# A change to a kernel

A Trainium2 kernel in raw Bass. Each change is traced through the code before it is run; then its result is given, and at the end why.

## The inputs

From the reference program:

~~~python
kernel_name = 'mk_flamingo_gated_d1_seqx_r4_2a2c68'
~~~

The reference program's inputs, by name, type and shape:

~~~text
x: float32 [4, 1024, 256]
ctx_1024: float32 [4, 77, 256]
g_xattn: float32 [1]
g_ffn: float32 [1]
L0_xattn_W_q: float32 [256, 256]
L0_xattn_b_q: float32 [256]
L0_xattn_W_k: float32 [256, 256]
L0_xattn_b_k: float32 [256]
L0_xattn_W_v: float32 [256, 256]
L0_xattn_b_v: float32 [256]
L0_xattn_W_o: float32 [256, 256]
L0_xattn_b_o: float32 [256]
L0_ffn_ln_g: float32 [256]
L0_ffn_ln_b: float32 [256]
L0_ffn_Wr: float32 [256, 7]
L0_ffn_W1: float32 [7, 256, 1024]
L0_ffn_W3: float32 [7, 256, 1024]
L0_ffn_W2: float32 [7, 1024, 256]
L0_ffn_W1s: float32 [256, 1024]
L0_ffn_W3s: float32 [256, 1024]
L0_ffn_W2s: float32 [1024, 256]
~~~

## The kernel

This version passes the check below. Parts that the changes do not touch are left out, as marked.

~~~python
from contextlib import ExitStack
import concourse.bass as bass
import concourse.mybir as mybir
F32 = mybir.dt.float32
F32R = mybir.dt.float32r
I32 = mybir.dt.int32
U32 = mybir.dt.uint32
ALU = mybir.AluOpType
ACT = mybir.ActivationFunctionType
AX = mybir.AxisListType
P = 128
B, S, D = 4, 1024, 256
SK = 77
H, DH = 16, 16
FF = 1024
E = 7
# ... lines 17 to 19 left out
N = 512
TT = N // P
NB = T // N
KD = D // P
NF = FF // P
NPAIR = H // 2
NG = H // 4
RT = 122
NR = CAP // RT
HALF = CAP // 2
NTT = T // P
NSL = E * NR
WCOLS = KD * FF
# ... lines 33 to 41 stand in the diff
TABLE_AT = 4
NSTEP0 = WCOLS // PIECE
MAX_HEADS = ((0, 6), (6, 12), (12, 16))
class Turn:
# ... lines 46 to 48 left out
    def at(self, n):
        return isinstance(self.n, int) and self.n == n
    def next(self):
# ... lines 52 to 69 stand in the diff
    nxt("transpose_x")
    do("attention_hi", b)
    up(1)
# ... lines 73 to 78 stand in the diff
    nxt("maxima", 0)
    up(3)
# ... lines 81 to 89 left out
    nxt("maxima", 2)
    down(4)
    down(5)
# ... lines 93 to 107 stand in the diff
        do("up", e, n)
    def down(n, e=f):
        do("down", e, n)
# ... lines 111 to 151 left out
    do("shared_out", b)
def token_blocks(eng, steps):
    def do(step, *args):
# ... lines 155 to 168 stand in the diff
    period(do, Turn(NB // 2 - 2, 1))
    period(do, Turn(NB // 2 - 1, 0))
    last_period(do, end)
# ... lines 172 to 185 left out
        self.eng, self.sem, self.base, self.k = eng, sem, base, 0
# ... lines 187 to 191 left out
def build(nc, a, out):
# ... lines 193 to 208 left out
    W0 = ar(0, 2, 3, WCOLS)
    W1_ = ar(48, 2, 3, WCOLS)
# ... lines 211 to 217 stand in the diff
    hTs = [ar(130, 2, KD, N), ar(106, 2, KD, N)]
    gT = ar(114, 2, RING, N)
    ctx_s = ar(114, 2, KD, B * SK)
    k_s = ar(119, 2, KD, B * SK)
    xe = [ar(130, 2, KD, CAP), ar(96, 2, KD, CAP)]
    wrs = sb("router_split", [P, KD, 2 * E], F32R)
    mtr = sb("row_max_T", [H, N], F32R)
# ... lines 225 to 234 left out
    xb = [af(0, TT, D), af(4, TT, D)]
    prob = [af(8, 2, N), af(12, 2, N)]
    vst = af(16, 2, 2, 4, P)
    vall = af(24, B, D)
    x1 = [af(28, TT, D), af(32, TT, D)]
    zb = af(36, TT, D)
    att = zb.rearrange("p a b -> p (a b)").rearrange("p (k n) -> p k n", k=KD)
# ... lines 242 to 249 left out
    watt_stage = af(8, 4, 2 * D)
    sh_stage = [af(32, WCOLS // 2), af(40, WCOLS // 2), gf.rearrange("p a n -> p (a n)")]
    ctx_f = af(36, KD, B, SK)
    ident = sb("ident", [P, P])
# ... lines 254 to 256 left out
    lgs = sb("logits_T", [2 * E, N])
    tbo = sb("gated_bias_o", [P, D])
    bvb = sb("bias_v", [SK, D])
    bq = sb("bias_q", [P, KD])
    bk = sb("bias_k", [P, KD])
    lng = sb("ln_gain", [P, KD])
    lnb = sb("ln_bias", [P, KD])
    wrf = sb("router_raw", [P, KD, E])
    gx = sb("gate_x", [P, 1])
    gy = sb("gate_f", [P, 1])
    tgx = sb("tanh_gate_x", [P, 1])
    tgf = sb("tanh_gate_f", [P, 1])
    passed = sb("all_set", [P, 1])
# ... lines 270 to 274 left out
    mx = sb("row_max", [P, TT, H])
# ... lines 276 to 281 left out
    bank = [ctx.enter_context(nc.psum_tensor(f"bank{j}", [P, 512], F32)) for j in range(8)]
    kscr = nc.dram_tensor("k_scratch", (2, D, B * SK), F32).ap()
    zscr = nc.dram_tensor("z_scratch", (T, D), F32).ap()
    at = {}
# ... lines 286 to 290 left out
        at[region_kb] = off + n
# ... lines 292 to 303 left out
    r_steps = rt(24, NR)
# ... lines 305 to 311 stand in the diff
    scores_ready exp_done pv_done recip_done attn_done ah_ready al_ready oproj_ready x1_ready mv2_ready rstd2_pre rstd2_ready
    z_ready z_stored zT_ready hh_ready hf_ready hl_ready lg_ready lgs_ready lgT_ready lg_done
# ... lines 314 to 317 left out
    sig = {n: sem(n) for n in names}
    stage_loaded = [sig["stage_loaded0"], sig["stage_loaded1"]]
    shared_loaded = [sig[f"shared_loaded{j}"] for j in range(3)]
    x_loaded = [sig["x_loaded0"], sig["x_loaded1"]]
    out_stored = [sig["out_stored0"], sig["out_stored1"]]
    x_rows = a["x"].rearrange("b s d -> (b s) d").rearrange("(n t p) d -> n p t d", t=TT, p=P)
# ... lines 324 to 332 left out
           a["L0_ffn_W2s"].rearrange("(k p) d -> p k d", p=P)]
# ... lines 334 to 372 stand in the diff
            m, part = h // 2, h % 2
            kk = wsv[m].shape[1] // 2
            sp.dma_start(sh_stage[h % 3].rearrange("p (k f) -> p k f", k=kk), wsv[m][:, part * kk:(part + 1) * kk])\
# ... lines 376 to 384 stand in the diff
                sp.wait_ge(sig["zeros_ready"], 1)
# ... lines 386 to 392 stand in the diff
                    for w in range(2):
                        sp.dma_start(kst[base + 16 * w:base + 16 * w + 16, :, w, :].bitcast(F32), ks[part, w, :, :, bt, :])\
# ... lines 395 to 406 stand in the diff
                sp.dma_start(qst[96:112, r0:r1, :].bitcast(F32),
                             mtr[:, :].bitcast(F32).unsqueeze(1).broadcast_to([H, r1 - r0, N])).then_inc(loaded, 16)
        def store_z(b):
            sp.wait_ge(sig["z_ready"], (b.n + 1) * TT)
            sp.dma_start(z_rows[b.n], zb).then_inc(sig["z_stored"], 16)
            if not (b.at(NB - 2) or b.at(NB - 1)):
                sp.dma_start(xb[b.c], x_rows[b.n + 2]).then_inc(x_loaded[b.c], 16)
        def store_out(b):
# ... lines 415 to 418 left out
        def load_weights(e):
            for j in range(3):
                sp.wait_ge(sig["wsplit_lo"], (e.n * 3 + 3 + j) * NSTEP0)
                buf, _ = matrix(e, j)
                sp.dma_start(stage[buf].rearrange("p (k f) -> p k f", k=wv[j].shape[2]), wv[j][e.n])\
                  .then_inc(stage_loaded[buf], 16)
        def expert(e):
            if not e.at(E - 1):
                load_weights(e.next())
        def first_weights(b):
# ... lines 429 to 436 stand in the diff
        sp.wait_ge(sig["scattered"], 16 * NR * E)
    @block.gpsimd
    def _(pool):
        st = Steps(pool, sig["pool_const"], 0)
        def do(ins):
            st.did(ins)
            st.wait()
        pool.sem_inc(sig["ye_free"], 1)
        do(pool.memset(ident[:, :], 0.0))
# ... lines 446 to 456 stand in the diff
                              pattern=[[1, P]], channel_multiplier=-1))
        do(pool.memset(vst[0:SK], 0.0))
# ... lines 459 to 466 stand in the diff
            apart(pool)
            pool.tensor_scalar(vs[0][:, :], mv[0][:, :, 1], EPS, None, ALU.add).then_inc(sig["rstd_pre"], 1)
# ... lines 469 to 471 left out
            pool.wait_ge(sig["tbo_ready"], 1)
            for t in range(TT):
                pool.tensor_tensor(xb[b.c][:, t], xb[b.c][:, t], tbo[:, :], ALU.add).then_inc(sig["xb_ready"], 1)
# ... lines 475 to 484 stand in the diff
                        src = vall[0:SK, b.i, :].rearrange("t (g w j d) -> t g w j d", g=2, w=2, j=4)[:, :, par, j, :]
                        pool.tensor_copy(vst[0:SK, :, par, j, val_at(par, j):val_at(par, j) + DH], src)\
                            .then_inc(sig["vst_ready"], 1)
                        pool.wait_ge(sig["vst_ready"], b.i * 8 + par * 4 + j + 1)
        def norm2(b):
# ... lines 490 to 527 left out
        def gather(n):
            pool.wait_ge(sig["gather_idx"], n)
            apart(pool)
            for t in range(NR):
                pool.indirect_dma_start(xg[0:RT, t, :], None, zscr,
                                        bass.IndirectOffsetOnAxis(ap=gidx[0:RT, t:t + 1].bitcast(U32), axis=0))\
# ... lines 534 to 540 stand in the diff
        def expert(e):
            if not e.at(E - 1):
                pool.wait_ge(sig["xeT_ready"], (e.n + 1) * 2 * KD)
                gather(e.n + 2)
            for half in range(2):
                pool.wait_ge(sig["acc_done"], T // P + (e.n * 2 + half + 1) * (NR // 2))
                apart(pool)
                for t in range(half * NR // 2, (half + 1) * NR // 2):
                    pool.indirect_dma_start(out2, bass.IndirectOffsetOnAxis(ap=sidx[e.c][0:RT, t:t + 1].bitcast(U32), axis=0),
                                            ye[0:RT, t, :], None, bounds_check=T - 1, oob_is_err=False,
                                            compute_op=ALU.add).then_inc(sig["scattered"], 16)
            pool.wait_ge(sig["scattered"], (e.n + 1) * NR * 16)
            pool.sem_inc(sig["ye_free"], 1)
# ... lines 554 to 580 stand in the diff
                act.copy(xT[:, 0, k], bank[6 + k][:, :]).then_inc(sig["xh_ready"], 1)
# ... lines 582 to 592 stand in the diff
                act.wait_ge(sig["pv_done"], b.n * NPAIR + p - 1)
            for w in range(2):
                last = act.activation(prob[p % 2][0:SK, w], bank[2 * (p % 2) + w][0:SK, :], ACT.Exp, scale=DH ** -0.5)
            last.then_inc(sig["exp_done"], 1)
        def first_scores(b):
            for p in range(2):
                exps(b, p)
# ... lines 600 to 610 stand in the diff
                act.activation(hTs[b.c][:, 0, k], bank[3 + k][:, :], ACT.Identity, bias=lnb[:, k:k + 1],
                               scale=lng[:, k:k + 1]).then_inc(sig["hh_ready"], 1)
        def logits(b):
            act.wait_ge(sig["lg_ready"], b.n + 1)
            act.copy(lgs[:, :], bank[5][0:2 * E, :]).then_inc(sig["lgs_ready"], 1)
# ... lines 616 to 618 left out
        def up(b, f):
# ... lines 620 to 649 left out
        def place(k):
            if k == 1:
                first_pieces(3)
        def store_last(b):
            if b.at(NB - 1):
                act.wait_ge(sig["acc_done"], NB * TT)
                act.dma_start(out_rows[b.n], x1[b.c]).then_inc(out_stored[b.c], 16)
# ... lines 657 to 666 stand in the diff
            for n in range(2 * NF + 1):
                if n < 2 * NF:
                    act.wait_ge(sig["a_ready"], base + n + 1)
                    if n >= 2:
                        act.wait_ge(sig["gmul_done"], base + n - 1)
                    act.activation(sil[n % 2][:, 0:HALF], bank[2 * (n % 2)][:, 0:HALF], ACT.Silu)\
                       .then_inc(sig["sil_done"], 1)
                if n >= 1:
                    act.wait_ge(sig["gmul_done"], base + n)
                    act.copy(gT[:, 0, (n - 1) % RING, 0:HALF], gf[:, (n - 1) % 2, 0:HALF]).then_inc(sig["gh_ready"], 1)
                if not e.at(E - 1) and n < NPIECE:
                    split_piece(e.next(), n)
                if not e.at(E - 1) and n in XT_AT:
                    xe_hi(e.next(), XT_AT.index(n))
# ... lines 681 to 714 stand in the diff
            st.wait()
            apart(dve)
            for t in range(TT):
                last = dve.bn_aggr(mv[which][:, t], stt[which][:, t])
# ... lines 719 to 721 left out
        def norm(b):
# ... lines 723 to 733 left out
        def transpose_x(b):
            for k in range(KD):
                dve.wait_ge(sig["xh_ready"], b.n * KD + k + 1)
                dve.tensor_tensor(xT[:, 1, k], bank[6 + k][:, :], xT[:, 0, k].bitcast(F32), ALU.subtract)\
                   .then_inc(sig["xl_ready"], 1)
# ... lines 739 to 746 stand in the diff
            for j, (h0, h1) in enumerate(MAX_HEADS):
                last = dve.tensor_reduce(mx[:, t, h0:h1],
                                         bank[3 + j][:, 0:(h1 - h0) * SK].rearrange("p (h t) -> p h t", t=SK), AX.X, ALU.max)
            last.then_inc(sig["m_done"], 1)
        def scores(b):
            dve.wait_ge(sig["z_stored"], b.n * 16)
            for g in range(NG):
                dve.wait_ge(sig["pv_done"], b.n * NPAIR + 2 * g + 2)
                dve.wait_ge(sig["hl_ready"], b.n * KD)
                dve.wait_ge(sig["attn_done"], b.n * NG + g)
                va, dn = (slice(0, 64), slice(64, 128)) if g % 2 == 0 else (slice(64, 128), slice(0, 64))
                dve.reciprocal(rc[va, :], bank[4 + g % 2][dn, :]).then_inc(sig["recip_done"], 1)
# ... lines 759 to 764 stand in the diff
            dve.wait_ge(out_stored[b.c], b.i * 16 + 16 * b.c)
            for t in range(TT):
                dve.wait_ge(sig["oproj_ready"], b.n * TT + t + 1)
                dve.scalar_tensor_tensor(out=x1[b.c][:, t], in0=bank[3 + t % 3][:, 0:D], scalar=tgx[:, 0:1],
                                         in1=xb[b.c][:, t], op0=ALU.mult, op1=ALU.add).then_inc(sig["x1_ready"], 1)
            dve.wait_ge(sig["x1_ready"], (b.n + 1) * TT)
# ... lines 771 to 773 left out
        def norm2(b):
# ... lines 775 to 815 left out
        def do(ins):
            rst.did(ins)
            rst.wait()
# ... lines 819 to 892 left out
        def xe_lo(e, g):
            k, half = g % KD, g // KD
            cols = slice(half * HALF, (half + 1) * HALF)
# ... lines 896 to 901 left out
            dve.tensor_tensor(xe[e.c][:, 1, k, cols], hf[:, 0:HALF], xe[e.c][:, 0, k, cols].bitcast(F32), ALU.subtract)\
               .then_inc(sig["xe_lo"], 1)
# ... lines 904 to 913 stand in the diff
            dve.tensor_copy(gw[e.c][0:RT, :], tabw[0:RT, bass.ds(e.n * NR, NR)]).then_inc(sig["gw_ready"], 1)
        def split_piece(e, n):
            m, j = n // 4, n % 4
            buf, _ = matrix(e, m)
            dve.wait_ge(sig["wsplit_hi"], e.n * NPIECE + 4 * NSTEP0 + n + 1)
            w = W1_ if e.c == 0 else W0
            cols = slice(j * PIECE, (j + 1) * PIECE)
# ... lines 921 to 959 left out
    def _(pe):
        def three(o, lhs, rhs, first, last):
# ... lines 962 to 985 stand in the diff
                        pe.wait_ge(sig["xn_ready"], b.n * TT + t + 1)
                    mm = pe.transpose(bank[6 + k][:, t * P:(t + 1) * P], xn[:, t, k * P:(k + 1) * P], ident[:, :])
# ... lines 988 to 994 stand in the diff
                    mm = three(bank[4 + m][:, :], [wat[:, j, 0, k, m * P:(m + 1) * P] for j in range(2)],
                               [xT[:, j, k] for j in range(2)], k == 0, k == KD - 1)
# ... lines 997 to 1024 stand in the diff
            pe.wait_ge(sig["exp_done"], b.n * NPAIR + p + 1)
            for w in range(2):
                h = 2 * p + w
                g, j = h // 4, h % 4
                mm = pe.matmul(bank[4 + g % 2][:, :], vst[0:SK, g // 2, g % 2, j, :], prob[p % 2][0:SK, w],
                               start=(j == 0), stop=(j == 3))
# ... lines 1031 to 1047 stand in the diff
                pe.wait_ge(sig["exp_done"], b.n * NPAIR + p - 1)
                pair_scores(b, p)
                pv(b, p - 1)
# ... lines 1051 to 1061 stand in the diff
            if not b.at(NB - 1):
                pe.wait_ge(sig["m_done"], (b.n + 1) * TT + 1)
            for k in range(KD):
                for t in range(TT):
                    if k == 0:
                        pe.wait_ge(sig["z_ready"], b.n * TT + t + 1)
                    mm = pe.transpose(bank[3 + k][:, t * P:(t + 1) * P], zb[:, t, k * P:(k + 1) * P], ident[:, :])
                mm.then_inc(sig["zT_ready"], 1)
        def logits(b):
# ... lines 1071 to 1073 left out
            for k in range(KD):
                for j in range(2):
                    mm = pe.matmul(bank[5][0:2 * E, :], wrs[:, k, :], hTs[b.c][:, j, k], start=(k + j == 0),
                                   stop=(k + j == 2))
            mm.then_inc(sig["lg_ready"], 1)
        def logits_T(b):
            pe.wait_ge(sig["lgs_ready"], b.n + 1)
            apart(pe)
            for t in range(TT):
                mm = pe.transpose(bank[3][:, 16 * t:16 * t + 2 * E], lgs[:, t * P:(t + 1) * P], ident[0:2 * E, 0:2 * E])
            mm.then_inc(sig["lgT_ready"], 1)
        def up(b, f):
            if b.at(0) and f == 0:
                pe.wait_ge(sig["wsplit_lo"], 4 * NSTEP0)
            for w, ready in ((0, sig["a_ready"]), (1, sig["b_ready"])):
# ... lines 1089 to 1092 left out
                for k in range(KD):
                    mm = three(bank[(2 * f + w) % 3][:, :],
# ... lines 1095 to 1097 left out
        def down(b, f):
            pe.wait_ge(sig["gl_ready"], b.n * NF + f + 1)
            for t in range(TT):
                o = bank[6 + t // 2][:, t % 2 * D:t % 2 * D + D]
                lhs = [gT[:, j, f % RING, t * P:(t + 1) * P] for j in range(2)]
                rhs = [W0[:, j, 2, f * D:(f + 1) * D] for j in range(2)]
                pe.matmul(o, lhs[0], rhs[0], start=(f == 0 and t % 2 == 0), stop=False, skip_group_check=True)
                pe.matmul(o, lhs[0], rhs[1], start=False, stop=False, skip_group_check=True)
                mm = pe.matmul(o, lhs[1], rhs[0], start=False, stop=(f == NF - 1), skip_group_check=True)
                if f == NF - 1:
                    mm.then_inc(sig["acc_ready"], 1)
# ... lines 1109 to 1121 left out
        def xpose(e, g):
# ... lines 1123 to 1127 left out
            for t in range(NR // 2):
                mm = pe.transpose(ps[:, t * RT:(t + 1) * RT], xg[0:RT, half * (NR // 2) + t, k * P:(k + 1) * P],
                                  ident[0:RT, 0:RT])
            mm.then_inc(sig["xeT_ready"], 1)
# ... lines 1132 to 1138 stand in the diff
        def expert(e):
            base = NB * NF + e.n * 2 * NF
            w = W1_ if e.c == 0 else W0
            def down(n):
                half, f = n // NF, n % NF
                pe.wait_ge(sig["gl_ready"], base + n + 1)
                if f == 0:
                    pe.wait_ge(sig["acc_done"], T // P + (e.n * 2 + half) * (NR // 2))
                for t in range(NR // 2):
                    mm = three(bank[4 + t][0:RT, 0:D], [gT[:, j, n % RING, t * RT:(t + 1) * RT] for j in range(2)],
                               [w[:, j, 2, f * D:(f + 1) * D] for j in range(2)], f == 0, f == NF - 1)
                    if f == NF - 1:
                        mm.then_inc(sig["acc_ready"], 1)
# ... lines 1152 to 1184 left out
    for name, src in [*INS.items(), *((n, n) for n in SAME)]:
# ... lines 1186 to 1195 left out
~~~

## The check

Each version is built for the chip and then run in the instruction-level simulator with its race detector on. The run must end, and the outputs must be finite and agree with the reference within bounds. A version can fail by a data race, a semaphore race, a deadlock, NaN or inf, wrong values, a read of memory that it has not written, or a refusal by the build. The simulator fills memory that was never written with NaN and refuses most reads of bytes that still belong to an earlier tile.

## Change 1, to the kernel above

~~~diff
--- before.py
+++ after.py
@@ -33,9 +33,10 @@
 PIECE = 512
 NPIECE = 3 * WCOLS // PIECE
 RING = 4
-NCONST = 11
+NCONST = 9
 NQST = 13
 XE_BANK = (3, 4, 5, 1)
+MT_BANK = (3, 6)
 XT_AT = (6, 8, 10, 12)
 OHB = 4
 OHV = 8
@@ -52,18 +53,46 @@
         return Turn(self.i, 1) if self.c == 0 else Turn(self.i + 1, 0)
     def prev(self):
         return Turn(self.i, 0) if self.c == 1 else Turn(self.i - 1, 1)
-def period(do, b, first=False):
+def first_period(do, b):
+    n = b.next()
+    do("project_keys")
+    do("norm", b)
+    do("keys_lo")
+    do("transpose_x", b)
+    do("queries", b)
+    do("norm", n)
+    do("project_values")
+    do("keys", b)
+    do("stack", b)
+    do("transpose_x", n)
+    do("queries", n)
+    for t in range(TT):
+        do("maxima", b, t)
+    do("maxima_T", b)
+    do("stack_maxima", b)
+    for t in range(TT):
+        do("maxima", n, t)
+    do("first_scores", b)
+    do("maxima_T", n)
+    do("scores", b)
+    do("stack", n)
+    do("stack_maxima", n)
+    do("first_scores", n)
+    do("attention_hi", b)
+    do("project", b)
+    do("norm2", b)
+    do("transpose_z", b)
+    do("norm", n.next())
+    do("logits", b)
+    do("logits_T", b)
+def period(do, b):
     n, f = b.next(), b.prev()
     def nxt(step, *args):
         do(step, n, *args)
     def up(k):
-        if first:
-            do("split_shared", k)
-        else:
-            do("up", f, k)
+        do("up", f, k)
     def down(k):
-        if not first:
-            do("down", f, k)
+        do("down", f, k)
     nxt("keys")
     do("scores", b)
     up(0)
@@ -73,6 +102,7 @@
     up(2)
     do("project", b)
     nxt("queries")
+    nxt("stack")
     do("norm2", b)
     down(0)
     down(1)
@@ -93,15 +123,14 @@
     nxt("maxima", 3)
     up(7)
     nxt("maxima_T")
-    if not first:
-        down(6)
-        do("last_hidden", f)
+    nxt("stack_maxima")
+    down(6)
+    do("last_hidden", f)
     nxt("first_scores")
     if not b.at(NB - 2):
         do("norm", n.next())
-    if not first:
-        down(7)
-        do("shared_out", f)
+    down(7)
+    do("shared_out", f)
 def last_period(do, b):
     f = b.prev()
     def up(n, e=f):
@@ -155,14 +184,7 @@
         if step in steps:
             steps[step](*args)
     start, end = Turn(0, 0), Turn(NB // 2 - 1, 1)
-    for step in ("keys", "norm", "transpose_x", "queries"):
-        do(step, start)
-    do("norm", start.next())
-    for t in range(TT):
-        do("maxima", start, t)
-    do("maxima_T", start)
-    do("first_scores", start)
-    period(do, start, first=True)
+    first_period(do, start)
     with eng.Fori(0, NB // 2 - 2) as i:
         period(do, Turn(i, 1))
         period(do, Turn(i + 1, 0))
@@ -211,7 +233,6 @@
     wat = ar(48, 2, 4, KD, D)
     xT = ar(64, 2, KD, N)
     qT = ar(72, 2, KD, N)
-    aT = qT
     qst = ar(80, NPAIR, N)
     kst = ar(96, NPAIR, 2, SK)
     kbd = ar(101, KD, 8, SK)
@@ -305,7 +326,7 @@
     r_row = rc[:, 0:OHB * RT].rearrange("p (a b) -> p a b", a=OHB)
     r_val = [rt(36, OHV, 2, NSL), rt(44, OHV, 2, NSL)]
     assert at[16] <= 8 * KB and at[24] <= 4 * KB and at[36] <= 4 * KB
-    names = """passed consts_loaded stage_loaded0 stage_loaded1 shared_loaded0 shared_loaded1 shared_loaded2 x_loaded0 x_loaded1 ident_ready zeros_ready pool_const
+    names = """passed consts_loaded ctx_loaded wk_loaded wq_loaded stage_loaded0 stage_loaded1 shared_loaded0 shared_loaded1 shared_loaded2 x_loaded0 x_loaded1 ident_ready zeros_ready ones_ready pool_const
     tanh_done wsplit_hi wsplit_lo tbo_ready ctx_hi ctx_lo wr_hi wr_ready kps_ready k_hi k_lo k_stored vps_ready v_ready
     mv_ready rstd_pre rstd_ready xn_ready xb_ready xT_ready xh_ready xl_ready q_ready qh_ready ql_ready
     qst_loaded qst_rest_loaded kst_loaded kbd_loaded vst_ready m_ready m_done mT_ready mtr_ready
@@ -334,39 +355,31 @@
     def matrix(e, m):
         buf = (e.c + m) % 2
         order = [(0, 0), (0, 2), (1, 1)] if buf == 0 else [(0, 1), (1, 0), (1, 2)]
-        before = 64 if buf == 0 else 0
+        before = 32 if buf == 0 else 0
         return buf, (e.i * 3 + order.index((e.c, m)) + 1) * 16 + before
+    def q_of(b):
+        return hTs[0] if b.at(0) else qT
     def apart(eng):
         eng.sem_inc(sig["passed"], 1)
     block = ctx.enter_context(nc.Block())
     @block.sync
     def _(sp):
-        n_const = 0
-        def const(dst, src, small=False):
-            nonlocal n_const
-            n_const += 1
-            sp.dma_start(dst, src, allow_slow_non_contiguous=small).then_inc(sig["consts_loaded"], 16)
         sp.sem_inc(out_stored[1], 16)
-        for c in range(2):
-            sp.dma_start(xb[c], x_rows[c]).then_inc(x_loaded[c], 16)
-        for j, w in enumerate(("WqT", "WkT", "WvT", "WoT")):
-            sp.dma_start(watt_stage[:, j], a[w].rearrange("(k p) d -> p k d", p=P)).then_inc(stage_loaded[0], 16)
         for k in range(KD):
-            const(ctx_f[:, k], a["ctxT"].rearrange("b (k p) t -> k p b t", p=P)[k])
-        const(bq[:, :], a["L0_xattn_b_q"].rearrange("(k p) -> p k", p=P), small=True)
-        const(bk[:, :], a["L0_xattn_b_k"].rearrange("(k p) -> p k", p=P), small=True)
-        const(lng[:, :], a["L0_ffn_ln_g"].rearrange("(k p) -> p k", p=P), small=True)
-        const(lnb[:, :], a["L0_ffn_ln_b"].rearrange("(k p) -> p k", p=P), small=True)
-        const(wrf[:, :, :], a["L0_ffn_Wr"].rearrange("(k p) e -> p k e", p=P))
-        const(bvb[:, :], a["L0_xattn_b_v"].partition_broadcast(SK))
-        const(tbo[:, :], a["L0_xattn_b_o"].partition_broadcast(P))
-        const(gx[:, :], a["g_xattn"].partition_broadcast(P))
-        const(gy[:, :], a["g_ffn"].partition_broadcast(P))
-        assert n_const == NCONST
-        sp.wait_ge(sig["k_lo"], KD)
-        for j in range(2):
-            sp.dma_start(kscr[j].rearrange("(k p) t -> p k t", p=P), k_s[:, j].bitcast(F32)).then_inc(sig["k_stored"], 16)
-        sp.wait_ge(sig["k_stored"], 32)
+            sp.dma_start(ctx_f[:, k], a["ctxT"].rearrange("b (k p) t -> k p b t", p=P)[k]).then_inc(sig["ctx_loaded"], 16)
+        def load_attention(j, loaded):
+            sp.dma_start(watt_stage[:, j], a[("WqT", "WkT", "WvT", "WoT")[j]].rearrange("(k p) d -> p k d", p=P))\
+              .then_inc(loaded, 16)
+        load_attention(1, sig["wk_loaded"])
+        sp.dma_start(xb[0], x_rows[0]).then_inc(x_loaded[0], 16)
+        load_attention(0, sig["wq_loaded"])
+        sp.dma_start(xb[1], x_rows[1]).then_inc(x_loaded[1], 16)
+        for j in (2, 3):
+            load_attention(j, stage_loaded[0])
+        def project_keys():
+            sp.wait_ge(sig["k_lo"], KD)
+            for j in range(2):
+                sp.dma_start(kscr[j].rearrange("(k p) t -> p k t", p=P), k_s[:, j].bitcast(F32)).then_inc(sig["k_stored"], 16)
         def load_shared(h):
             if h >= 3:
                 sp.wait_ge(sig["wsplit_lo"], NSTEP0 + 2 * (h - 2))
@@ -376,9 +389,10 @@
               .then_inc(shared_loaded[h % 3], 16)
         for h in range(3):
             load_shared(h)
-        def split_shared(k):
-            if 1 <= k <= 3:
-                load_shared(k + 2)
+        def load_more_shared(b):
+            if b.at(0):
+                for h in range(3, 6):
+                    load_shared(h)
         def load_keys(b):
             if b.c == 0:
                 bt = b.i
@@ -386,7 +400,9 @@
                 sp.wait_ge(sig["m_done"], b.n * TT)
                 kd = kscr.rearrange("s (g j d) (b t) -> s j d g b t", g=KD, j=8, b=B)
                 for j in range(8):
-                    sp.dma_start(kbd[16 * j:16 * j + 16, :, j, :].bitcast(F32), kd[0, j, :, :, bt, :]).then_inc(sig["kbd_loaded"], 16)
+                    src = k_s[16 * j:16 * j + 16, 0, :, 0:SK].bitcast(F32) if b.at(0) else kd[0, j, :, :, bt, :]
+                    sp.dma_start(kbd[16 * j:16 * j + 16, :, j, :].bitcast(F32), src).then_inc(sig["kbd_loaded"], 16)
+                sp.wait_ge(sig["k_stored"], 32)
                 sp.wait_ge(sig["scores_ready"], b.n * NPAIR)
                 ks = kscr.rearrange("s (r w d) (b t) -> s w d r b t", w=2, d=DH, b=B)
                 for base, part in ((0, 0), (32, 0), (64, 1)):
@@ -395,12 +411,14 @@
                           .then_inc(sig["kst_loaded"], 16)
         def stack_queries(b):
             sp.wait_ge(sig["qh_ready"], (b.n + 1) * KD)
+            if b.at(1):
+                sp.wait_ge(sig["scores_ready"], NPAIR)
             for r in range(4):
                 for base in (0, 64):
-                    sp.dma_start(qst[base:base + 32, r::4, :].bitcast(F32), qT[32 * r:32 * r + 32, 0].bitcast(F32)).then_inc(sig["qst_loaded"], 16)
+                    sp.dma_start(qst[base:base + 32, r::4, :].bitcast(F32), q_of(b)[32 * r:32 * r + 32, 0].bitcast(F32)).then_inc(sig["qst_loaded"], 16)
             sp.wait_ge(sig["ql_ready"], (b.n + 1) * KD)
             for r in range(4):
-                sp.dma_start(qst[32:64, r::4, :].bitcast(F32), qT[32 * r:32 * r + 32, 1].bitcast(F32)).then_inc(sig["qst_loaded"], 16)
+                sp.dma_start(qst[32:64, r::4, :].bitcast(F32), q_of(b)[32 * r:32 * r + 32, 1].bitcast(F32)).then_inc(sig["qst_loaded"], 16)
         def stack_maxima(b):
             sp.wait_ge(sig["mtr_ready"], b.n + 1)
             for r0, r1, loaded in ((0, 2, sig["qst_loaded"]), (2, NPAIR, sig["qst_rest_loaded"])):
@@ -429,8 +447,9 @@
             store_z(b)
             if b.at(NB - 1):
                 load_weights(Turn(0, 0))
-        token_blocks(sp, {"keys": load_keys, "queries": stack_queries, "maxima_T": stack_maxima, "norm2": first_weights,
-                          "split_shared": split_shared, "shared_out": store_out})
+        token_blocks(sp, {"project_keys": project_keys, "keys": load_keys, "stack": stack_queries,
+                          "stack_maxima": stack_maxima, "norm2": first_weights, "scores": load_more_shared,
+                          "shared_out": store_out})
         with_experts(sp, expert)
         for c in range(2):
             sp.wait_ge(out_stored[c], 16 * NB // 2 + 16 * c)
@@ -446,11 +465,11 @@
         pool.affine_select(out=ident[:, :], in_=ident[:, :], compare_op=ALU.not_equal, fill=1.0, base=0,
                            pattern=[[-1, P]], channel_multiplier=1).then_inc(sig["ident_ready"], 1)
         do(pool.memset(kbd.bitcast(F32), 0.0))
+        kneg = kst[96:112].rearrange("p a b t -> p (a b) t")
         do(pool.memset(kst.bitcast(F32), 0.0))
-        kneg = kst[96:112].rearrange("p a b t -> p (a b) t")
         do(pool.affine_select(out=kneg, in_=kneg.bitcast(F32), compare_op=ALU.not_equal, fill=-1.0, base=0,
                               pattern=[[-1, H], [0, SK]], channel_multiplier=1))
-        do(pool.memset(qst.bitcast(F32), 0.0))
+        pool.memset(passed[:, :], 0.0).then_inc(sig["zeros_ready"], 1)
         do(pool.memset(nhalf[:, :], -0.5))
         do(pool.memset(mones[:, :], 1.0))
         do(pool.affine_select(out=lower[:, :], in_=mones[:, :], compare_op=ALU.is_gt, fill=0.0, base=0,
@@ -459,8 +478,7 @@
         for par in range(2):
             for j in range(4):
                 do(pool.memset(vst[0:SK, :, par, j, den_at(par, j):den_at(par, j) + DH], 1.0))
-        pool.memset(passed[:, :], 0.0).then_inc(sig["zeros_ready"], 1)
-        pool.wait_ge(sig["v_ready"], B)
+        pool.memset(passed[:, :], 0.0).then_inc(sig["ones_ready"], 1)
         def norm(b):
             pool.wait_ge(sig["rstd_ready"], b.n)
             pool.wait_ge(sig["mv_ready"], b.n + 1)
@@ -475,10 +493,13 @@
         def attention_lo(b):
             for k in range(KD):
                 pool.wait_ge(sig["ah_ready"], b.n * KD + k + 1)
+                aT = q_of(b)
                 pool.tensor_tensor(aT[:, 1, k], att[:, k], aT[:, 0, k].bitcast(F32), ALU.subtract)\
                     .then_inc(sig["al_ready"], 1)
         def stationary_values(b):
             if b.c == 0:
+                if b.at(0):
+                    pool.wait_ge(sig["v_ready"], B)
                 pool.wait_ge(sig["pv_done"], b.n * NPAIR)
                 for par in range(2):
                     for j in range(4):
@@ -534,7 +555,7 @@
                     .then_inc(sig["gathered"], 16)
         def first_gather():
             gather(1)
-        token_blocks(pool, {"norm": norm, "scores": attention_lo, "transpose_x": stationary_values, "norm2": norm2,
+        token_blocks(pool, {"norm": norm, "scores": attention_lo, "stack": stationary_values, "norm2": norm2,
                             "choose": route_const, "slots": onehot_values, "table": first_gather})
         for c in range(2):
             pool.wait_ge(out_stored[c], 16 * NB // 2 + 16 * c)
@@ -554,27 +575,48 @@
         with_experts(pool, expert)
     @block.scalar
     def _(act):
-        act.wait_ge(sig["consts_loaded"], 16 * NCONST)
-        act.activation(tgx[:, :], gx[:, :], ACT.Tanh).then_inc(sig["tanh_done"], 1)
-        act.activation(tgf[:, :], gy[:, :], ACT.Tanh).then_inc(sig["tanh_done"], 1)
-        act.copy(ctx_s[:, 0], ctx_f.rearrange("p k b t -> p k (b t)")).then_inc(sig["ctx_hi"], 1)
-        act.copy(wrs[:, :, 0:E], wrf[:, :, :]).then_inc(sig["wr_hi"], 1)
-        def split_hi(dst_hi, m, piece, src):
-            act.copy(dst_hi, src).then_inc(sig["wsplit_hi"], 1)
-        act.wait_ge(stage_loaded[0], 64)
-        for j in range(NSTEP0):
-            split_hi(wat[:, 0, j], 0, j, watt_stage[:, j])
-        for k in range(KD):
-            act.wait_ge(sig["kps_ready"], k + 1)
-            act.activation(k_s[:, 0, k], bank[k][:, 0:B * SK], ACT.Identity, bias=bk[:, k:k + 1])\
-               .then_inc(sig["k_hi"], 1)
-        def split_shared(k):
-            for n in range(2 * k, min(2 * k + 2, NPIECE)):
-                m, j, h = n // 4, n % 4, n // 2
-                if n % 2 == 0:
-                    act.wait_ge(shared_loaded[h % 3], 16 * (h // 3 + 1))
-                split_hi(W0[:, 0, m, j * PIECE:(j + 1) * PIECE], m, j,
-                         sh_stage[h % 3][:, n % 2 * PIECE:(n % 2 + 1) * PIECE])
+        n_const = 0
+        def const(dst, src, small=False):
+            nonlocal n_const
+            n_const += 1
+            act.dma_start(dst, src, allow_slow_non_contiguous=small).then_inc(sig["consts_loaded"], 16)
+        const(bk[:, :], a["L0_xattn_b_k"].rearrange("(k p) -> p k", p=P), small=True)
+        const(bq[:, :], a["L0_xattn_b_q"].rearrange("(k p) -> p k", p=P), small=True)
+        const(lng[:, :], a["L0_ffn_ln_g"].rearrange("(k p) -> p k", p=P), small=True)
+        const(lnb[:, :], a["L0_ffn_ln_b"].rearrange("(k p) -> p k", p=P), small=True)
+        const(wrf[:, :, :], a["L0_ffn_Wr"].rearrange("(k p) e -> p k e", p=P))
+        const(bvb[:, :], a["L0_xattn_b_v"].partition_broadcast(SK))
+        const(tbo[:, :], a["L0_xattn_b_o"].partition_broadcast(P))
+        const(gx[:, :], a["g_xattn"].partition_broadcast(P))
+        const(gy[:, :], a["g_ffn"].partition_broadcast(P))
+        assert n_const == NCONST
+        def split_attention(j):
+            act.copy(wat[:, 0, j], watt_stage[:, j]).then_inc(sig["wsplit_hi"], 1)
+        def project_keys():
+            act.wait_ge(sig["ctx_loaded"], 16 * KD)
+            act.copy(ctx_s[:, 0], ctx_f.rearrange("p k b t -> p k (b t)")).then_inc(sig["ctx_hi"], 1)
+            act.wait_ge(sig["wk_loaded"], 16)
+            split_attention(1)
+            act.wait_ge(sig["wq_loaded"], 16)
+            split_attention(0)
+            act.wait_ge(sig["consts_loaded"], 16 * NCONST)
+            act.activation(tgx[:, :], gx[:, :], ACT.Tanh).then_inc(sig["tanh_done"], 1)
+            act.activation(tgf[:, :], gy[:, :], ACT.Tanh).then_inc(sig["tanh_done"], 1)
+            for k in range(KD):
+                act.wait_ge(sig["kps_ready"], k + 1)
+                act.activation(k_s[:, 0, k], bank[k][:, 0:B * SK], ACT.Identity, bias=bk[:, k:k + 1])\
+                   .then_inc(sig["k_hi"], 1)
+        def project_values():
+            act.wait_ge(stage_loaded[0], 32)
+            for j in (2, 3):
+                split_attention(j)
+            act.copy(wrs[:, :, 0:E], wrf[:, :, :]).then_inc(sig["wr_hi"], 1)
+        def split_shared(h):
+            act.wait_ge(shared_loaded[h % 3], 16 * (h // 3 + 1))
+            for j in range(2):
+                m, col = h // 2, (h % 2 * 2 + j) * PIECE
+                act.copy(W0[:, 0, m, col:col + PIECE], sh_stage[h % 3][:, j * PIECE:(j + 1) * PIECE])\
+                   .then_inc(sig["wsplit_hi"], 1)
         def transpose_x(b):
             for k in range(KD):
                 act.wait_ge(sig["xT_ready"], b.n * KD + k + 1)
@@ -582,11 +624,14 @@
         def queries(b):
             for k in range(KD):
                 act.wait_ge(sig["q_ready"], b.n * KD + k + 1)
-                act.activation(qT[:, 0, k], bank[4 + k][:, :], ACT.Identity, bias=bq[:, k:k + 1])\
+                act.activation(q_of(b)[:, 0, k], bank[4 + k][:, :], ACT.Identity, bias=bq[:, k:k + 1])\
                    .then_inc(sig["qh_ready"], 1)
         def maxima_T(b):
             act.wait_ge(sig["mT_ready"], b.n + 1)
-            act.copy(mtr[:, :], bank[3][0:H, :]).then_inc(sig["mtr_ready"], 1)
+            if b.at(1):
+                act.wait_ge(sig["qst_loaded"], 16 * NQST)
+                act.wait_ge(sig["qst_rest_loaded"], 16)
+            act.copy(mtr[:, :], bank[MT_BANK[b.at(1)]][0:H, :]).then_inc(sig["mtr_ready"], 1)
         def exps(b, p):
             act.wait_ge(sig["scores_ready"], b.n * NPAIR + p + 1)
             if p >= 2:
@@ -600,11 +645,13 @@
         def scores(b):
             for p in range(2, NPAIR):
                 exps(b, p)
+                if b.at(0):
+                    split_shared(p - 2)
             act.wait_ge(sig["attn_done"], b.n * NG + 2)
-            act.copy(aT[:, 0, 0], att[:, 0]).then_inc(sig["ah_ready"], 1)
+            act.copy(q_of(b)[:, 0, 0], att[:, 0]).then_inc(sig["ah_ready"], 1)
         def attention_hi(b):
             act.wait_ge(sig["attn_done"], (b.n + 1) * NG)
-            act.copy(aT[:, 0, 1], att[:, 1]).then_inc(sig["ah_ready"], 1)
+            act.copy(q_of(b)[:, 0, 1], att[:, 1]).then_inc(sig["ah_ready"], 1)
         def transpose_z(b):
             for k in range(KD):
                 act.wait_ge(sig["zT_ready"], b.n * KD + k + 1)
@@ -657,10 +704,11 @@
         def first_tokens():
             for g in range(4):
                 xe_hi(Turn(0, 0), g)
-        token_blocks(act, {"first_scores": first_scores, "scores": scores, "attention_hi": attention_hi,
+        token_blocks(act, {"project_keys": project_keys, "project_values": project_values,
+                           "first_scores": first_scores, "scores": scores, "attention_hi": attention_hi,
                            "transpose_x": transpose_x, "queries": queries, "maxima_T": maxima_T,
                            "transpose_z": transpose_z, "logits": logits, "up": up, "last_hidden": last_hidden,
-                           "split_shared": split_shared, "choose": choose, "count": count, "place": place,
+                           "choose": choose, "count": count, "place": place,
                            "first_tokens": first_tokens, "shared_out": store_last})
         def expert(e):
             base = NB * NF + e.n * 2 * NF
@@ -681,34 +729,40 @@
         with_experts(act, expert)
     @block.vector
     def _(dve):
-        dve.wait_ge(sig["tanh_done"], 2)
-        dve.tensor_scalar(tbo[:, :], tbo[:, :], tgx[:, 0:1], None, ALU.mult).then_inc(sig["tbo_ready"], 1)
-        dve.wait_ge(sig["ctx_hi"], 1)
-        dve.tensor_tensor(ctx_s[:, 1], ctx_f.rearrange("p k b t -> p k (b t)"), ctx_s[:, 0].bitcast(F32),
-                          ALU.subtract).then_inc(sig["ctx_lo"], 1)
-        dve.wait_ge(sig["wr_hi"], 1)
-        dve.tensor_tensor(wrs[:, :, E:2 * E], wrf[:, :, :], wrs[:, :, 0:E].bitcast(F32), ALU.subtract)\
-           .then_inc(sig["wr_ready"], 1)
-        for j in range(NSTEP0):
-            dve.wait_ge(sig["wsplit_hi"], j + 1)
+        def split_attention(n, j):
+            dve.wait_ge(sig["wsplit_hi"], n + 1)
             dve.tensor_tensor(wat[:, 1, j], watt_stage[:, j], wat[:, 0, j].bitcast(F32), ALU.subtract)\
                .then_inc(sig["wsplit_lo"], 1)
-        for k in range(KD):
-            dve.wait_ge(sig["k_hi"], k + 1)
-            dve.scalar_tensor_tensor(out=k_s[:, 1, k], in0=bank[k][:, 0:B * SK], scalar=bk[:, k:k + 1],
-                                     in1=k_s[:, 0, k].bitcast(F32), op0=ALU.add, op1=ALU.subtract)\
-               .then_inc(sig["k_lo"], 1)
-        for b in range(B):
-            dve.wait_ge(sig["vps_ready"], b + 1)
-            dve.tensor_tensor(vall[0:SK, b], bank[2 + b % 2][0:SK, 0:D], bvb[:, :], ALU.add)\
-               .then_inc(sig["v_ready"], 1)
-        def split_shared(k):
-            for n in range(2 * k, min(2 * k + 2, NPIECE)):
-                m, j, h = n // 4, n % 4, n // 2
-                cols = slice(j * PIECE, (j + 1) * PIECE)
-                dve.wait_ge(sig["wsplit_hi"], NSTEP0 + n + 1)
-                dve.tensor_tensor(W0[:, 1, m, cols], sh_stage[h % 3][:, n % 2 * PIECE:(n % 2 + 1) * PIECE],
-                                  W0[:, 0, m, cols].bitcast(F32), ALU.subtract).then_inc(sig["wsplit_lo"], 1)
+        def project_keys():
+            dve.wait_ge(sig["ctx_hi"], 1)
+            dve.tensor_tensor(ctx_s[:, 1], ctx_f.rearrange("p k b t -> p k (b t)"), ctx_s[:, 0].bitcast(F32),
+                              ALU.subtract).then_inc(sig["ctx_lo"], 1)
+            split_attention(0, 1)
+            split_attention(1, 0)
+        def keys_lo():
+            for k in range(KD):
+                dve.wait_ge(sig["k_hi"], k + 1)
+                dve.scalar_tensor_tensor(out=k_s[:, 1, k], in0=bank[k][:, 0:B * SK], scalar=bk[:, k:k + 1],
+                                         in1=k_s[:, 0, k].bitcast(F32), op0=ALU.add, op1=ALU.subtract)\
+                   .then_inc(sig["k_lo"], 1)
+            dve.wait_ge(sig["tanh_done"], 2)
+            dve.tensor_scalar(tbo[:, :], tbo[:, :], tgx[:, 0:1], None, ALU.mult).then_inc(sig["tbo_ready"], 1)
+        def project_values():
+            split_attention(2, 2)
+            split_attention(3, 3)
+            dve.wait_ge(sig["wr_hi"], 1)
+            dve.tensor_tensor(wrs[:, :, E:2 * E], wrf[:, :, :], wrs[:, :, 0:E].bitcast(F32), ALU.subtract)\
+               .then_inc(sig["wr_ready"], 1)
+            for b in range(B):
+                dve.wait_ge(sig["vps_ready"], b + 1)
+                dve.tensor_tensor(vall[0:SK, b], bank[2 + b % 2][0:SK, 0:D], bvb[:, :], ALU.add)\
+                   .then_inc(sig["v_ready"], 1)
+        def split_shared(h):
+            for j in range(2):
+                m, col = h // 2, (h % 2 * 2 + j) * PIECE
+                dve.wait_ge(sig["wsplit_hi"], NSTEP0 + 2 * h + j + 1)
+                dve.tensor_tensor(W0[:, 1, m, col:col + PIECE], sh_stage[h % 3][:, j * PIECE:(j + 1) * PIECE],
+                                  W0[:, 0, m, col:col + PIECE].bitcast(F32), ALU.subtract).then_inc(sig["wsplit_lo"], 1)
         def norm_stats(st, which, src, ready):
             for t in range(TT):
                 st.did(dve.bn_stats(stt[which][:, t], src[:, t]))
@@ -739,8 +793,8 @@
         def queries(b):
             for k in range(KD):
                 dve.wait_ge(sig["qh_ready"], b.n * KD + k + 1)
-                dve.scalar_tensor_tensor(out=qT[:, 1, k], in0=bank[4 + k][:, :], scalar=bq[:, k:k + 1],
-                                         in1=qT[:, 0, k].bitcast(F32), op0=ALU.add, op1=ALU.subtract)\
+                dve.scalar_tensor_tensor(out=q_of(b)[:, 1, k], in0=bank[4 + k][:, :], scalar=bq[:, k:k + 1],
+                                         in1=q_of(b)[:, 0, k].bitcast(F32), op0=ALU.add, op1=ALU.subtract)\
                    .then_inc(sig["ql_ready"], 1)
         def maxima(b, t):
             dve.wait_ge(sig["m_ready"], b.n * TT + t + 1)
@@ -759,6 +813,9 @@
                 dve.wait_ge(sig["recip_done"], b.n * NG + g + 1)
                 dve.tensor_tensor(att[va, g // 2], bank[4 + g % 2][va, :], rc[va, :], ALU.mult)\
                    .then_inc(sig["attn_done"], 1)
+                if b.at(0) and g < 3:
+                    for h in (2 * g, 2 * g + 1):
+                        split_shared(h)
         def project(b):
             st = Steps(dve, sig["dve_s2"], b.n * 7)
             dve.wait_ge(sig["xb_ready"], (b.n + 1) * TT)
@@ -904,10 +961,10 @@
         def first_tokens():
             for g in range(4):
                 xe_lo(Turn(0, 0), g)
-        token_blocks(dve, {"norm": norm, "scores": scores, "transpose_x": transpose_x, "project": project,
+        token_blocks(dve, {"project_keys": project_keys, "keys_lo": keys_lo, "project_values": project_values, "norm": norm, "scores": scores, "transpose_x": transpose_x, "project": project,
                            "queries": queries, "norm2": norm2, "transpose_z": transpose_z, "logits_T": logits_T,
                            "maxima": maxima, "up": up, "last_hidden": last_hidden, "shared_out": shared_out,
-                           "split_shared": split_shared, "choose": choose, "count": count,
+                           "choose": choose, "count": count,
                            "slots": slots, "place": place, "table": table, "first_tokens": first_tokens})
         def index_now(e):
             dve.tensor_copy(sidx[e.c][0:RT, :], tabs[0:RT, bass.ds(e.n * NR, NR)]).then_inc(sig["sidx_ready"], 1)
@@ -962,24 +1019,26 @@
             pe.matmul(o, lhs[0], rhs[0], start=first, stop=False)
             pe.matmul(o, lhs[0], rhs[1], start=False, stop=False)
             return pe.matmul(o, lhs[1], rhs[0], start=False, stop=last)
-        pe.wait_ge(sig["ctx_lo"], 1)
-        pe.wait_ge(sig["wsplit_lo"], NSTEP0)
-        for m in range(KD):
-            for k in range(KD):
-                last = three(bank[m][:, 0:B * SK], [wat[:, j, 1, k, m * P:(m + 1) * P] for j in range(2)],
-                             [ctx_s[:, j, k] for j in range(2)], k == 0, k == KD - 1)
-            last.then_inc(sig["kps_ready"], 1)
-        for b in range(B):
-            if b >= 2:
-                pe.wait_ge(sig["v_ready"], b - 1)
-            for k in range(KD):
-                last = three(bank[2 + b % 2][0:SK, 0:D], [ctx_s[:, j, k, b * SK:(b + 1) * SK] for j in range(2)],
-                             [wat[:, j, 2, k] for j in range(2)], k == 0, k == KD - 1)
-            last.then_inc(sig["vps_ready"], 1)
-        pe.wait_ge(sig["ident_ready"], 1)
-        pe.wait_ge(sig["k_lo"], KD)
-        pe.wait_ge(sig["v_ready"], B)
+        def project_keys():
+            pe.wait_ge(sig["ctx_lo"], 1)
+            pe.wait_ge(sig["wsplit_lo"], 1)
+            for m in range(KD):
+                for k in range(KD):
+                    last = three(bank[m][:, 0:B * SK], [wat[:, j, 1, k, m * P:(m + 1) * P] for j in range(2)],
+                                 [ctx_s[:, j, k] for j in range(2)], k == 0, k == KD - 1)
+                last.then_inc(sig["kps_ready"], 1)
+        def project_values():
+            pe.wait_ge(sig["wsplit_lo"], NSTEP0 - 1)
+            for b in range(B):
+                if b >= 2:
+                    pe.wait_ge(sig["v_ready"], b - 1)
+                for k in range(KD):
+                    last = three(bank[2 + b % 2][0:SK, 0:D], [ctx_s[:, j, k, b * SK:(b + 1) * SK] for j in range(2)],
+                                 [wat[:, j, 2, k] for j in range(2)], k == 0, k == KD - 1)
+                last.then_inc(sig["vps_ready"], 1)
         def transpose_x(b):
+            if b.at(0):
+                pe.wait_ge(sig["ident_ready"], 1)
             for k in range(KD):
                 for t in range(TT):
                     if k == 0:
@@ -988,7 +1047,11 @@
                 mm.then_inc(sig["xT_ready"], 1)
         def queries(b):
             pe.wait_ge(sig["xl_ready"], (b.n + 1) * KD)
-            if not b.at(0):
+            if b.at(0):
+                pe.wait_ge(sig["wsplit_lo"], 2)
+            elif b.at(1):
+                pe.wait_ge(sig["ql_ready"], KD)
+            else:
                 pe.wait_ge(sig["x1_ready"], b.n * TT - 1)
             for m in range(KD):
                 for k in range(KD):
@@ -997,28 +1060,37 @@
                 mm.then_inc(sig["q_ready"], 1)
         def maxima(b, t):
             if t == 0:
-                pe.wait_ge(sig["x1_ready"], b.n * TT)
-                pe.wait_ge(sig["ql_ready"], (b.n + 1) * KD)
+                if not b.at(0) and not b.at(1):
+                    pe.wait_ge(sig["x1_ready"], b.n * TT)
+                if b.at(0):
+                    pe.wait_ge(sig["v_ready"], B)
+                    pe.wait_ge(sig["ql_ready"], 2 * KD)
+                elif b.at(1):
+                    pe.wait_ge(sig["mtr_ready"], 1)
+                else:
+                    pe.wait_ge(sig["ql_ready"], (b.n + 1) * KD)
                 if b.c == 0:
                     pe.wait_ge(sig["kbd_loaded"], (b.i + 1) * 128)
             else:
                 pe.wait_ge(sig["m_done"], b.n * TT + t)
-            if t == 1 and not b.at(0):
+            if t == 1 and not b.at(0) and not b.at(1):
                 pe.wait_ge(sig["lg_done"], b.n)
             for j, (h0, h1) in enumerate(MAX_HEADS):
                 for k in range(KD):
                     g0, g1 = max(h0, 8 * k), min(h1, 8 * k + 8)
                     if g0 < g1:
-                        mm = pe.matmul(bank[3 + j][:, (g0 - h0) * SK:(g1 - h0) * SK], qT[:, 0, k, t * P:(t + 1) * P],
+                        mm = pe.matmul(bank[3 + j][:, (g0 - h0) * SK:(g1 - h0) * SK], q_of(b)[:, 0, k, t * P:(t + 1) * P],
                                        kbd[:, k, g0 - 8 * k:g1 - 8 * k, :], start=True, stop=True)
             mm.then_inc(sig["m_ready"], 1)
         def maxima_T(b):
             pe.wait_ge(sig["m_done"], (b.n + 1) * TT)
             for t in range(TT):
-                mm = pe.transpose(bank[3][0:H, t * P:(t + 1) * P], mx[:, t], ident[:, :])
+                mm = pe.transpose(bank[MT_BANK[b.at(1)]][0:H, t * P:(t + 1) * P], mx[:, t], ident[:, :])
             mm.then_inc(sig["mT_ready"], 1)
         def pv(b, p):
             if p == 0:
+                if b.at(0):
+                    pe.wait_ge(sig["ones_ready"], 1)
                 pe.wait_ge(sig["vst_ready"], (b.i + 1) * 8)
             if p % 2 == 0 and p >= 4:
                 pe.wait_ge(sig["attn_done"], b.n * NG + p // 2 - 1)
@@ -1031,17 +1103,21 @@
             mm.then_inc(sig["pv_done"], 1)
         def pair_scores(b, p):
             for w in range(2):
-                mm = pe.matmul(bank[2 * (p % 2) + w][0:SK, :], kst[:, p, w, :], qst[:, p, :], start=True, stop=True)
+                mm = pe.matmul(bank[2 * (p % 2) + w][0:SK, :], kst[0:112, p, w, :], qst[0:112, p, :], start=True, stop=True)
             mm.then_inc(sig["scores_ready"], 1)
         def first_scores(b):
             pe.wait_ge(sig["qst_loaded"], (b.n + 1) * 16 * NQST)
             if b.c == 0:
                 pe.wait_ge(sig["kst_loaded"], (b.i + 1) * 96)
+            if b.at(0):
+                pe.wait_ge(sig["m_done"], 2 * TT)
             if not (b.at(0) or b.at(1)):
                 pe.wait_ge(sig["gmul_done"], (b.n - 1) * NF)
             for p in range(2):
                 pair_scores(b, p)
         def scores(b):
+            if b.at(1):
+                pe.wait_ge(sig["lg_done"], 1)
             pv(b, 0)
             pe.wait_ge(sig["qst_rest_loaded"], (b.n + 1) * 16)
             for p in range(2, NPAIR):
@@ -1051,11 +1127,13 @@
             pv(b, NPAIR - 1)
         def project(b):
             pe.wait_ge(sig["al_ready"], (b.n + 1) * KD)
+            if b.at(0):
+                pe.wait_ge(sig["exp_done"], NPAIR + 2)
             for t in range(TT):
                 if t >= 3:
                     pe.wait_ge(sig["x1_ready"], b.n * TT + t - 2)
                 for k in range(KD):
-                    mm = three(bank[3 + t % 3][:, 0:D], [aT[:, j, k, t * P:(t + 1) * P] for j in range(2)],
+                    mm = three(bank[3 + t % 3][:, 0:D], [q_of(b)[:, j, k, t * P:(t + 1) * P] for j in range(2)],
                                [wat[:, j, 3, k] for j in range(2)], k == 0, k == KD - 1)
                 mm.then_inc(sig["oproj_ready"], 1)
         def transpose_z(b):
@@ -1132,7 +1210,7 @@
         def first_tokens():
             for g in range(4):
                 xpose(Turn(0, 0), g)
-        token_blocks(pe, {"transpose_x": transpose_x, "queries": queries, "maxima": maxima, "maxima_T": maxima_T,
+        token_blocks(pe, {"project_keys": project_keys, "project_values": project_values, "transpose_x": transpose_x, "queries": queries, "maxima": maxima, "maxima_T": maxima_T,
                           "first_scores": first_scores, "scores": scores, "project": project, "transpose_z": transpose_z, "logits": logits,
                           "logits_T": logits_T, "up": up, "down": down, "count": count, "place": place,
                           "first_tokens": first_tokens})
~~~

### Trace

1. The diff, in order.
 - Constants: NCONST 11 to 9, new MT_BANK=(3,6).
 - Schedule: `first_period` replaces the prologue plus `period(first=True)`; steps `stack` and `stack_maxima` are split off.
 - Buffers: alias `aT` is dropped; `q_of(b)` is hTs[0] for block 0, otherwise qT.
 - Semaphores: ctx_loaded, wk_loaded, wq_loaded and ones_ready are new; stage_loaded[0] gets 32 early instead of 64.
 - SP: loads reordered, kbd of block 0 taken from k_s, shared loads 3..5 moved to `scores`.
 - Pool: the qst memset goes, zeros_ready comes earlier, the v_ready wait moves.
 - ACT, DVE, PE: prologues become steps, shared splits move into `scores(0)`, and waits for blocks 0 and 1 are new. Score matmuls use partitions 0:112.

2. Counts. ACT issues nine const DMAs: 144 = 16*9. ctx_loaded gets two, and 32 is waited. stage_loaded[0] gets j=2,3, so 32 is waited, and `matrix` now has `before = 32`. qst_loaded per block: 4*2 + 4 + 1 = 13 = NQST. NSTEP0 = 2048/512 = 4; splits 4+12 = 16 = 4*NSTEP0, which `up` and `split_piece` expect. These agree.

3. Is qst read unwritten now that the memset is gone? Rows 0:32 and 64:96 come from q hi, 32:64 from q lo, 96:112 from mtr; `r::4` over r=0..3 covers all eight pairs. The matmul reads `qst[0:112, p, :]`. Rows 112:128 are unread. Pairs 2..7 of the maxima rows are guarded by qst_rest_loaded. Closed by the 0:112 slice.

4. Does kbd get the right bytes from k_s? kd part 0 for j is partition 16j+d of half g, columns of batch 0. `k_s[16 * j:16 * j + 16, 0, :, 0:SK]` has the same [16, 2, 77]. SP has waited k_lo=2 in project_keys, and ACT's hi writes precede the lo ones. zeros_ready follows the kbd and kst memsets, each finished by `do`. The kscr read waits `k_stored` 32.

5. Start-up waits. Could DVE read constants early? The DVE top-level tanh_done wait is gone, but keys_lo waits tanh_done 2, which ACT raises after consts_loaded 144; bvb, wrf and tbo are read only from there on. bk is read after k_hi, itself after that wait. wsplit order on ACT is j=1,0,2,3; DVE waits 1,2,3,4 in the same order. PE needs 1 for keys, 2 for queries, 3 for values (j=2). ident_ready is kept in transpose_x(0).

6. Does the tbo move deadlock? Pool's norm waits `tbo_ready`, now raised in keys_lo after DVE's norm(0). The printed Pool work DVE needs, rstd_pre, precedes that wait. keys_lo needs k_hi, which needs PE project_keys, which needs ctx_lo and wsplit_lo 1, both issued by DVE before norm(0). The middle of `norm` is left out. No cycle in the printed lines.

7. Banks at start-up. Keys use 0,1; transposes 6,7; queries 4,5; values 2,3. transpose_x(1) rewrites 6,7 after PE waited xl_ready 2. queries(1) rewrites 4,5 after ql_ready 2. maxima(0) takes 3,4,5 after v_ready 4 and ql_ready 4, so the values in bank 3 and both query blocks are drained. maxima_T(0) waits m_done 4, writes bank 3; maxima(1) waits mtr_ready 1. first_scores(0) writes bank 3 for p=1 only after m_done 8. maxima_T(1) uses bank 6, whose last readers finished before xl_ready 4.

8. Could mx or mtr be overwritten under a reader? DVE's maxima(1) follow m_ready increments that PE issues after maxima_T(0); matmuls complete in program order per the Trainium skill's TensorE page. mtr of block 1 waits qst_loaded 208 and qst_rest_loaded 16, so both DMAs of block 0 have landed. Could block 1's increments meet that wait? Its stack waits scores_ready 8, which needs exp_done values ACT raises only after that wait. Ordered.

9. qst reuse. stack(1) begins after `scores_ready` 8, all eight pair matmuls of block 0 done. mtr rows for block 1 are queued behind it on SP, after mtr_ready 2. PE then waits 416 before first_scores(1).

10. Shared splits inside scores(0), by hand.
 - ACT: exps 2, split 0, exps 3, split 1, exps 4, split 2, exps 5, split 3, exps 6, split 4, exps 7, split 5.
 - Split 3 needs load 3, which SP issues at wsplit_lo 6, that is DVE's h=0 in g=0; g=0 needs pv_done 2, hence exp_done 2. Met.
 - Load 4 needs 8 (h=1, g=0). Load 5 needs 10 (h=2, first in g=1); g=1 needs pv_done 4, exp_done 4, already issued before split 3.
 - g=1's h=3 needs split 3 only. pv(4) needs attn_done 1 and pv(6) attn_done 2, both raised before the splits of that g.
 - g=2 needs pv_done 6, so exp_done 6; h=4,5 then wait splits 4,5, which need nothing later. SP reaches these loads after stack_maxima(0), so qst_rest is not held up.
 No cycle. Stage reuse is closed by the wsplit_lo waits, since DVE's lo pass waits wsplit_hi.

11. Aliased memory. prob overlaps watt_stage; the exps wait scores_ready, which follows m_done and v_ready from DVE after its four splits. att overlaps ctx_f, whose readers feed ctx_lo long before. x1[1] overlaps sh_stage[0]; it is written in project(1), after DVE's own split 3.

12. hTs[0] as the q and attention buffer of block 0. Attention hi is written after attn_done 2; the maxima matmuls and qst DMAs that read q were waited by PE before the first scores. attention_lo and project use the same `q_of`. transpose_z(0) overwrites it after zT_ready, which PE issues behind project. Block 1's q in qT survives because block 0 no longer uses qT. queries(2) keeps its x1_ready guard.

13. Tail of first_period. project(0) writes bank 3 after `exp_done` 10, ACT's reading of first_scores(1); ACT does that before attention_hi(0). scores(1) waits lg_done 1 before pv and pair 3 reuse banks 4 and 3. norm(2) finds xb[0] from store_z(0), which SP reaches after stack_maxima(1). Pool's stack(0) waits v_ready 4; PE waits ones_ready and vst_ready 8. In a middle period, `stack` for n=2 waits pv_done 16, after scores(1), which precedes it on PE.

14. Legality. K=112 from partition 0 is within 128; Pool touches only SBUF; DMAs avoid PSUM, which the Trainium skill's PSUM page requires. `b.at` gives a bool, so MT_BANK indexing holds, and loop Turns give False.

15. Weighing. No fault was met. The riskiest new access is bank 3, shared by maxima, maxima_T, first scores and project across blocks 0 and 1; it is closed by `pe.wait_ge(sig["m_done"], 2 * TT)` and the exp_done 10 wait. Left-out norm lines leave some doubt. The forecast is a pass.

Verdict before the run: it passes the check (chance of passing: 82 in 100).

### Result

The version failed with a data race.

~~~text
PsumBankConflict: PSUM bank conflict (core 0): DVE READ(bank3) and the earlier PE WRITE(bank3) both use PSUM bank 3, partitions 0-31, and nothing orders them: the earlier instruction is PE instruction #200 and engine DVE is only synchronized with PE instructions through #192.
Prior Instruction I-4557 :  PE Matmult out=[dt.float32@bank3_set:[[512, 77], [1, 512]]] in=[dt.float32r@split_operands_set+22016:[[36352, 112], [1, 512]], dt.float32r@split_operands_set+25115:[[36352, 112], [1, 77]]] start_tensor_calc=True stop_tensor_calc=True tile_size=(128, 128) tile_position=(0, 0)  update:S[scores_ready]++1
Current Instruction I-2370 : DVE TensorCopy wait:S[lgT_ready]>=1 out=[dt.float32@logit_parts_set:[[448, 128], [1, 56]]] in=[dt.float32@bank3_set:[[512, 128], [16, 4], [1, 14]]]  update:S[lg_done]++1
~~~

## Trying a fix

DVE's TensorCopy is block 0's logits_T copy: it waits lgT_ready 1, reads bank 3 and raises lg_done. PE's matmul is pair 3, w=1: 22016 = 80*256 + 3*512 in qst, 25115 = 96*256 + 7*77 in kst. Block 0's scores and block 1's first two pairs precede logits_T on PE, so this is scores(1). It runs as `period(do, Turn(i, 1))` inside Fori, where `n` is no int and `at(1)` is False. The added guard `if b.at(1)` is therefore never built. The repair must order that pair after lg_done 1 without `if b.at(1)` in `scores`. Counting lg_done by `b.n` does so, as maxima does. The other printed `at(1)` tests serve steps that first_period runs for block 1 with an integer Turn.

~~~diff
--- before.py
+++ after.py
@@ -1117,6 +1117,5 @@
                 pair_scores(b, p)
         def scores(b):
-            if b.at(1):
-                pe.wait_ge(sig["lg_done"], 1)
+            pe.wait_ge(sig["lg_done"], b.n)
             pv(b, 0)
             pe.wait_ge(sig["qst_rest_loaded"], (b.n + 1) * 16)
~~~

In the loop's first pass PE now waits lg_done 1 before pv and pair 3, so DVE has left bank 3. Block 0 waits for zero; later blocks repeat a count that maxima already waited. DVE's logits_T(0) needs only lgT_ready, which PE raised before scores(1), so no cycle appears. The remaining risk is a later fault that this stop hid, mainly in the rearranged first loop pass and in left-out lines. Chance of passing: 86 in 100.

The patched version passed the check.

The run passes, so it bears out the missing wait; the patched version was not run on a chip. The patch cures the fault. With the wait ahead of pv 0, block 1's pv 0, pair 2 and pv 1, which do not touch bank 3, now wait for the copy too. PE's `up` has a guard, `b.at(0)`, that is dead in the same way: block 0 reaches it from the loop, but `project`'s `al_ready` wait already follows the splits.

## Why change 1 failed

The rule is in `at`, which returns `isinstance(self.n, int) and self.n == n`: a wait under `if b.at(...)` is emitted only for a static Turn. Before the change, `maxima` of block 1 waited `lg_done` 1 at t == 1. The change moves those maxima earlier and exempts block 1.

A chip is exposed too: the Trainium skill's PSUM page says a TensorE write and a VectorE read of one bank and quadrant at once raise `PSUM_COLLISION` and spoil the read.

The trace in hindsight. Step 13 went wrong: "scores(1) waits lg_done 1 before pv and pair 3 reuse banks 4 and 3." It took the `if b.at(1)` line as emitted without asking which Turn reaches it.

Step 14 then states "loop Turns give False", used only for the MT_BANK index. Put beside the printed schedule, that true statement refutes the sentence of step 13: `first_period` calls `do("scores", b)` for block 0 only.

Step 7 covered bank 3 only up to first_scores, and step 15 named bank 3 as the risk but closed it with waits that precede the logits copy. The patched version counts `lg_done` by `b.n`, which holds for a loop Turn as well.

To carry over. When a wait is guarded by a block number that must be a Python int, check whether that block's call is made in the unrolled part or inside the dynamic loop, where the guard is false and the wait is missing.
